# A change to a kernel

A Trainium2 kernel in raw Bass. Each change is traced through the code before it is run; then its result is given, and at the end why.

## The inputs

From the reference program:

~~~python
kernel_name = 'mk_gnn_preln_d2_gnn_r16_1deaf7'
~~~

The reference program's inputs, by name, type and shape:

~~~text
x: float32 [6250, 256]
src: int32 [100000]
dst: int32 [100000]
L0_gnn_Wp1: float32 [256, 256]
L0_gnn_bp1: float32 [256]
L0_gnn_Wm1: float32 [256, 512]
L0_gnn_bm1: float32 [256]
L0_gnn_Wm2: float32 [256, 512]
L0_gnn_bm2: float32 [256]
L0_gnn_Wm3: float32 [256, 512]
L0_gnn_bm3: float32 [256]
L0_gnn_ln2_g: float32 [256]
L0_gnn_ln2_b: float32 [256]
L0_gnn_ln3_g: float32 [256]
L0_gnn_ln3_b: float32 [256]
L1_gnn_Wq: float32 [256, 256]
L1_gnn_bq: float32 [256]
L1_gnn_Wk: float32 [256, 256]
L1_gnn_bk: float32 [256]
L1_gnn_Wv: float32 [256, 256]
L1_gnn_bv: float32 [256]
L1_gnn_Wo: float32 [256, 256]
L1_gnn_bo: float32 [256]
~~~

## The kernel

This version passes the check below. Parts that the changes do not touch are left out, as marked.

~~~python
from contextlib import ExitStack
import concourse.bass as bass
from concourse import mybir
F32, BF16, I32, I16 = mybir.dt.float32, mybir.dt.bfloat16, mybir.dt.int32, mybir.dt.int16
ALU, ACT, AX = mybir.AluOpType, mybir.ActivationFunctionType, mybir.AxisListType
P = 128
D = 256
KC = D // P
HEADS = 8
HD = D // HEADS
EPS = 1e-5
NEG = -1e30
FAR = 1_000_000.0
ACC = D + HEADS
KV = 2 * D
STATE = ACC + HEADS
SLOT = 4
R = 3
UN = 7
J = 9
C = 3
STEPS = J // C
UB = 3
W = 1024
COLS = W.bit_length() - 1
LEVELS = COLS + P.bit_length() - 1
NODES = 8192
class Count:
    def __init__(self, sem, start=0):
        self.sem, self.base = sem, start
    def of(self, i, u, per=UN):
        return self.base + (i * per + (u + 1))
    def close(self, n):
        self.base += n
class Chain:
    def __init__(self, eng, sem):
        self.eng, self.sem, self.base = eng, sem, 0
    def inc(self, ins):
        ins.then_inc(self.sem, 1)
        self.base += 1
        return self.base
    def link(self, ins):
        self.eng.wait_ge(self.sem, self.inc(ins))
def staged(eng, steps, un, stages):
    stages = [(delay, stage, rest[0] if rest else steps) for delay, stage, *rest in stages]
    turns = -(-max(delay + count for delay, _, count in stages) // un)
    def turn(i, active):
        for u in range(un):
            started = []
            for delay, stage, count in stages:
                d, uu = divmod(u - delay, un)
# ... lines 52 to 60 left out
def gnn_kernel(nc, x, src, dst, wp1, bp1, wm1, bm1, wm2, bm2, wm3, bm3, g2, b2, g3, b3,
               wq, bq, wk, bk, wv, bv, wo, bo, out):
    N, E = x.shape[0], src.shape[0]
# ... lines 64 to 66 left out
    NB = -(-(-(-E // P)) // J)
    NB = -(-NB // UB) * UB
    CH = NB * J
# ... lines 70 to 73 left out
    NBA = -(-(-(-RP // R)) // UB) * UB
    RP = NBA * R
    SL = RP * SLOT
# ... lines 77 to 93 left out
    with ExitStack() as top:
# ... lines 95 to 97 left out
        def sb(stack, name, shape, dt=F32):
            names[name] = names.get(name, 0) + 1
            return stack.enter_context(nc.sbuf_tensor(f"{name}_{names[name]}", shape, dt))
        def sem(name):
            return top.enter_context(nc.semaphore(name))
        X = sb(top, "X", [P, NT, D])
        pass_lists = sb(top, "pass_lists", [P, CH + 2 * J + CH])
        src_ix, reset = pass_lists[:, 0:CH + 2 * J].bitcast(I32), pass_lists[:, CH + 2 * J:CH + 2 * J + CH]
        dst_ix = sb(top, "dst_ix", [P, max(CH + 2 * J, SL + UB * R * SLOT)], I32)
# ... lines 107 to 111 left out
        fix_ix = sb(top, "fix_ix", [P, C], I32)
        row_fix_ix = sb(top, "row_fix_ix", [P, R], I32)
        flag = sb(top, "flag", [P, C])
# ... lines 115 to 126 left out
        trio = top.enter_context(nc.psum_tensor("trio", [P, 3 * 512], F32))
        wide = top.enter_context(nc.psum_tensor("wide", [P, 3 * 512], F32))
        tail = top.enter_context(nc.psum_tensor("tail", [P, 2 * 512], F32))
        bank = [t[:, n * 512:(n + 1) * 512] for t in (trio, wide) for n in range(3)] + [tail[:, n * 512:(n + 1) * 512] for n in range(2)]
        bank = bank[0:3] + [bank[6]] + bank[3:6] + [bank[7]]
# ... lines 132 to 146 left out
        RING = UB * STEPS
        s_in = [Count(sem(f"s_in{r}")) for r in range(RING)]
# ... lines 149 to 151 left out
        c_fold, c_state = Count(sem("c_fold")), Count(sem("c_state"))
# ... lines 153 to 163 left out
        TURNED = (0, 1, 0, 1, 0, 1, 0)
        PRODUCT = (0, 1, 2, 0, 1, 2, 1)
        def prior(u, ring):
            return next(v for v in range(u - 1, u - UN - 1, -1) if ring[v % UN] == ring[u])
        def ps_T(u):
            return bank[TURNED[u]][:, 0:D]
        def ps_T3(u):
            return bank[(0, 1, 3)[PRODUCT[u]]][:, 0:D]
        def ps_small(u):
            return bank[2 + 2 * PRODUCT[u]][:, 0:D]
        def ps_wide(u):
            return bank[3 + 2 * PRODUCT[u]][:, :]
# ... lines 176 to 230 left out
        class Marks:
            def __init__(self, st, order, CH, reset, fix, flag, space, chains):
                self.order, self.CH, self.reset, self.fix, self.flag, self.chains = order, CH, reset, fix, flag, chains
# ... lines 234 to 244 left out
            def pool(self, g):
                g.iota(self.jpi[:, :], [[1, self.chains], [self.chains, self.CH // self.chains]], base=0, channel_multiplier=0).then_inc(s_const, 1)
                g.iota(self.first_i[:, :], [[0, 1]], base=0, channel_multiplier=self.CH).then_inc(s_const, 1)
# ... lines 248 to 252 left out
            def vector(self, v):
# ... lines 254 to 257 left out
                own, fresh = chained(nearf[:, 1:CH + 1]), chained(neq[:, 0:CH])[:, :, 0]
# ... lines 259 to 264 left out
                chain.inc(v.tensor_scalar(self.reset[:, :], neq[:, 0:CH], NEG, None, ALU.mult))
                chain.link(v.tensor_scalar(jp[:, :], jp[:, :], FAR, None, ALU.add))
                chain.inc(v.memset(chained(self.reset[:, 0:CH])[:, :, 0], NEG))
                chain.link(v.scalar_tensor_tensor(out=jp[:, :], in0=neq[:, 1:CH + 1], scalar=-FAR, in1=jp[:, :],
                                                  op0=ALU.mult, op1=ALU.add))
                chain.inc(v.tensor_tensor(flag[:, :], own[:, :, 0], own[:, :, CH // chains - 1], ALU.not_equal))
# ... lines 271 to 276 left out
            def close(self):
                s_misc2.close(32)
        def norm_stages(v, a, of_y):
            def stats(i, u):
                at = chain.inc(v.bn_stats(stat[:, u, :], of_y(i, u)))
                yield
                hold(v, "vector", chain.sem, at)
                v.bn_aggr(mv[:, u, :], stat[:, u, :]).then_inc(c_stat.sem, 1)
            def recip(i, u):
                v.wait_ge(c_sd.sem, c_sd.of(i, u))
                tile = bass.ds(i * UN + u, 1)
                at = chain.inc(v.reciprocal(rstd[:, tile], sd[:, u:u + 1]))
                yield
                v.wait_ge(chain.sem, at)
                v.scalar_tensor_tensor(out=nmr[:, tile], in0=mv[:, u, 0:1], scalar=-1.0,
                                       in1=rstd[:, tile], op0=ALU.mult, op1=ALU.mult).then_inc(c_norm.sem, 1)
            def sqrt(i, u):
                a.wait_ge(c_stat.sem, c_stat.of(i, u))
                a.activation(sd[:, u:u + 1], mv[:, u, 1:2], ACT.Sqrt, bias=eps[:, 0:1]).then_inc(c_sd.sem, 1)
            return stats, recip, sqrt
        def project(weights, emit, stores, store_sp, per_out, now, later, beside=None, scatter=None, start=None):
            loaded = s_misc2.base + 16 * len(now)
            turned, banks = (ps_T3, PRODUCT) if len(weights) == 1 else (ps_T, TURNED)
            with scope() as st, block() as blk:
                h, hT = ring(st, "h"), ring(st, "hT")
                @blk.vector
                def _(v):
                    stats, recip, _ = norm_stages(v, None, lambda i, u: X[:, i * UN + u, :])
                    def arrived(i, u):
# ... lines 306 to 316 left out
                    stages = [(0, arrived if start else stats), (2, recip), (7, finish)]
                    if beside:
                        stages.append((12, lambda i, u: beside(v), 1))
                    staged(v, NT, UN, stages)
                @blk.scalar
                def _(a):
# ... lines 323 to 325 left out
                    def relu(i, u):
                        a.wait_ge(c_norm.sem, c_norm.of(i, u))
                        a.wait_ge(c_T.sem, c_T.of(i - 1, u))
                        a.activation(h[:, u, :], X[:, i * UN + u, :], ACT.Relu, bias=nmr[:, bass.ds(i * UN + u, 1)],
                                     scale=rstd[:, bass.ds(i * UN + u, 1)]).then_inc(c_h.sem, 1)
                    def evac(i, u):
                        a.wait_ge(c_T.sem, c_T.of(i, u))
                        a.wait_ge(c_mm.sem, c_mm.of(i - 1, u))
                        a.activation(hT[:, u, :], turned(u), ACT.Copy).then_inc(c_hT.sem, 1)
                    staged(a, NT, UN, [(1, sqrt), (3, relu), (5, evac)])
                @blk.tensor
                def _(pe):
                    def turn(i, u):
                        pe.wait_ge(c_h.sem, c_h.of(i, u))
                        pe.wait_ge(c_hT.sem, c_hT.of(i, prior(u, banks)))
                        for k in range(KC):
                            t = pe.transpose(turned(u)[:, k * P:(k + 1) * P], h[:, u, k * P:(k + 1) * P], ident[:, :])
# ... lines 343 to 384 left out
                        def store(i, u):
                            sp.wait_ge(c_out.sem, c_out.of(i, u))
                            store_sp(sp, i, u)
                        staged(sp, NT, UN, [(7, store)])
                        for u in range(UN):
                            sp.wait_ge(s_st[u].sem, s_st[u].base + (NT // UN) * 16 * stores)
            s_misc2.close(16 * len(now))
            for c in (c_stat, c_sd, c_norm, c_h, c_T, c_hT, c_mm, c_out):
                c.close(NT)
# ... lines 394 to 401 stand in the diff
                    if marks:
                        marks.pool(g)
                    side.start_pool(g)
                    def gather(i, b):
                        for k in range(J):
                            j, c = divmod(k, C)
                            r, at = b * STEPS + j, c * (CH // C) + (i * UB + b) * STEPS + j
# ... lines 409 to 415 stand in the diff
                def _(v):
# ... lines 417 to 442 stand in the diff
                    if marks:
                        marks.sync(sp)
                    side.sync(sp)
                    def store(i, b):
# ... lines 447 to 455 stand in the diff
                    for kept in s_kept:
                        sp.wait_ge(kept.sem, kept.base + (NB // UB) * 16)
                @blk.tensor
                def _(pe):
                    staged(pe, NB, UB, side.tensor(pe, *tiles.tensor(pe)))
                @blk.scalar
# ... lines 462 to 472 stand in the diff
                            if step < NB * STEPS - 1:
                                keep_state(step)
                        return stage
                    fill, evac = tiles.scalar(a)
# ... lines 477 to 484 stand in the diff
            if marks:
                marks.close()
            side.close()
            tiles.close()
        class LayerInput:
# ... lines 490 to 496 stand in the diff
                    v.tensor_tensor(U[:, i * UB + b, :], self.product, self.bias[:, :], ALU.add).then_inc(c_keep.sem, 1)
                def add_bias(i, b):
                    v.tensor_tensor(X[:, i * UB + b, :], X[:, i * UB + b, :], self.to_x[:, :], ALU.add)
                return [(1, keep, NT)] + ([(0, add_bias, NT)] if self.to_x is not None else [])
            def scalar(self, a):
                def relu(i, b):
                    a.wait_ge(c_T.sem, c_T.of(i - 1, b, UB))
                    a.activation(self.h[:, b, :], X[:, i * UB + b, :], ACT.Relu, bias=nmr[:, bass.ds(i * UB + b, 1)],
                                 scale=rstd[:, bass.ds(i * UB + b, 1)]).then_inc(c_h.sem, 1)
                def evac(i, b):
                    a.wait_ge(c_T.sem, c_T.of(i, b, UB))
                    a.activation(self.hT[:, :], self.turned, ACT.Copy).then_inc(c_hT.sem, 1)
# ... lines 509 to 514 left out
            def tensor(self, pe):
                def turn(i, b):
# ... lines 517 to 521 left out
                    for k in range(KC):
                        t = pe.transpose(self.turned[:, k * P:(k + 1) * P], self.h[:, b, k * P:(k + 1) * P], ident[:, :])
                    t.then_inc(c_T.sem, 1)
                def multiply(i, b):
                    pe.wait_ge(c_hT.sem, c_hT.of(i, b, UB))
                    for k in range(KC):
                        m = pe.matmul(self.product, self.hT[:, k * P:(k + 1) * P], self.w[:, k, :], start=(k == 0), stop=(k == KC - 1))
                    m.then_inc(c_mm.sem, 1)
                return (0, turn, NT), (1, multiply, NT)
            def close(self):
                for c in (c_T, c_hT, c_mm, c_keep):
                    c.close(NT)
                if self.from_x:
                    c_h.close(NT)
                else:
                    for b in range(UB):
                        s_tile[b].close(len(range(b, NT, UB)) * 16)
# ... lines 539 to 542 left out
        class Sort:
            def __init__(self, st):
# ... lines 545 to 552 left out
                self.before = sb(st, "before", [NT, P, 2])
# ... lines 554 to 572 left out
                assert self.cut <= NB and len(self.plan) - self.cut <= NB
                self.const0 = const_base[0]
                const_base[0] += 2
            def start_pool(self, g):
                g.iota(self.number[:, :], [[0, 1]], base=0, channel_multiplier=1).then_inc(s_const, 1)
# ... lines 578 to 581 left out
            def step(self, v, n, slot, second):
# ... lines 583 to 651 left out
            def cross(self, v, k, j, q, made, swaps):
                v.wait_ge(self.ready, made)
                v.wait_ge(self.swaps, swaps + 1)
                own = self.sign[:, j + 1:j + 2] if j == k - COLS - 1 else self.both[:, j:j + 1]
                v.scalar_tensor_tensor(out=self.full[1 - q][:, :], in0=self.full[q][:, :], scalar=own, in1=self.swapped,
# ... lines 657 to 685 left out
            def fillers(self, v, second):
                def slot(at):
                    def stage(i, b):
                        self.step(v, i * UB + b, at, second)
                    return stage
                return {1: [(0, slot(0))], 3: [(0, slot(1))], 5: [(0, slot(2))], 7: [(0, slot(3))], 8: [(0, slot(4))]}
        def divide(v, a, by, quot, rest, ti, tf):
# ... lines 693 to 700 left out
            for op, bound, step in ((ALU.is_lt, 0.0, -1.0), (ALU.is_ge, float(by), 1.0)):
                chain.link(v.tensor_scalar(tf, rest, bound, step, op, ALU.mult))
# ... lines 703 to 707 left out
        class Degrees:
            KEEP_AT = 7
            LOW = P // 2
            PER, RING = 11, 2
# ... lines 712 to 714 left out
            def __init__(self, st, sort):
                self.sort = sort
                self.HIGH = NT * P // self.LOW
                PER, RING = self.PER, self.RING
                sizes, start = [2 * PER * self.LOW] * RING + [2 * PER * self.HIGH] * RING, 0
                self.hot = sb(st, "hot", [P, max(sum(sizes), 2 * (5 * CH + 5))], BF16)
                parts = []
                for size in sizes:
                    parts.append(self.hot[:, start:start + size].rearrange("p (k l e) -> p k l e", k=PER, l=2))
# ... lines 724 to 730 stand in the diff
                HIGH, parts, start = self.HIGH, [], 0
                space = self.hot[:, :].bitcast(F32)
                for size in [2 * HIGH] + 15 * [NT]:
                    parts.append(space[:, start:start + size])
                    start += size
                self.f_sums, self.by_dst, self.by_src, self.f_has, ti, *sets = parts
                self.f_ti, self.f_tot, self.f_cum, self.f_stepped = ti.bitcast(I32), sets[0:3], sets[3:6], sets[6:10]
                self.f_first, = sets[10:]
                self.turned = bank[2][0:NT, 0:2 * P]
                self.upto = sb(st, "upto", [P, P])
                self.const0 = const_base[0]
                const_base[0] += 2
            def start_pool(self, g):
                self.sort.start_pool(g)
                g.iota(self.ti[:, 0:P], [[1, P]], base=0, channel_multiplier=0).then_inc(s_const, 1)
                g.affine_select(out=self.upto[:, :], in_=ones[:, :], compare_op=ALU.is_ge, fill=0.0, base=0,
                                pattern=[[1, P]], channel_multiplier=-1).then_inc(s_const, 1)
            def start(self, v):
                v.wait_ge(s_const, self.const0 + 2)
                chain.link(v.tensor_copy(self.iota, self.ti[:, 0:self.HIGH]))
                for n, key in enumerate((dst_ix, src_ix)):
                    chain.link(v.tensor_scalar(self.ti[:, :], key[:, 0:CH], self.LOW - 1, None, ALU.bitwise_and))
                    chain.link(v.tensor_copy(self.key_low[:, :, n], self.ti[:, :]))
                    chain.link(v.tensor_scalar(self.ti[:, :], key[:, 0:CH], self.LOW.bit_length() - 1, None, ALU.logical_shift_right))
                    chain.link(v.tensor_copy(self.key_high[:, :, n], self.ti[:, :]))
            def vector(self, v):
                def make(to, key, width, j):
                    def stage(i, b):
                        n = i * UB + b
# ... lines 760 to 766 stand in the diff
                                        key[:, n * self.PER:n * self.PER + some, :].rearrange("p k l -> p (k l)")[:, :, None].to_broadcast([P, 2 * some, width]),
                                        ALU.is_equal).then_inc(self.oh, 1)
                    return stage
                def perm(i, b):
                    self.sort.make_perm(v, i * UB + b - 20)
                fillers = {0: [(0, perm)], 4: [(0, make(self.high, self.key_high, self.HIGH, 1))]} | self.sort.fillers(v, False)
                fillers[1] = [(0, make(self.low, self.key_low, self.LOW, 0))] + fillers[1]
                found = self.find(v)
                def find(i, b):
# ... lines 776 to 779 left out
                for k in range(J):
                    fillers[k] = fillers.get(k, []) + [(0, find)]
                return fillers
            def product(self, n):
                return bank[2][:, n * NT:(n + 1) * NT]
# ... lines 785 to 791 left out
            def sum_up(self, pe):
                pe.wait_ge(s_dve.sem, s_dve.base + 2)
                for k, own in enumerate((self.by_dst, rows_own[:, :], self.by_src)):
                    pe.matmul(self.product(2 * k), self.upto[:, :], own, start=True, stop=True)
                    m = pe.matmul(self.product(2 * k + 1), ones[:, :], own, start=True, stop=True)
                m.then_inc(s_pe.sem, 1)
            def turn_ranks(self, pe):
                pe.wait_ge(s_dve.sem, s_dve.base + 3)
                for k, of_node in enumerate((self.f_cum[2], self.f_first)):
                    t = pe.transpose(self.turned[:, k * P:(k + 1) * P], of_node, ident[:, :])
# ... lines 802 to 807 left out
            def own_rows(self, v):
                v.wait_ge(s_pe.sem, s_pe.base + 1)
                for n, to in enumerate((self.by_dst, self.by_src)):
                    for half in range(2):
                        rows_of = slice(half * self.LOW, (half + 1) * self.LOW)
                        cols = slice(n * self.HIGH + half, (n + 1) * self.HIGH, 2)
# ... lines 814 to 827 left out
            def row_index(self, v, c, own, by, chains, none):
                chain.link(v.tensor_scalar(self.f_has, own, 0.0, None, ALU.is_gt))
                yield
                quot, rest, sub, step = self.f_stepped
                yield from divide(v, c, by, quot, rest, self.f_ti, sub)
                yield from divide(v, rest, by // chains, quot, step, self.f_ti, sub)
                chain.link(v.scalar_tensor_tensor(out=c, in0=step, scalar=chains - 1.0, in1=c, op0=ALU.mult, op1=ALU.add))
# ... lines 835 to 843 left out
            def place_nodes(self, v):
                v.wait_ge(s_pe.sem, s_pe.base + 2)
                for k, (own, none, dest) in enumerate(((self.by_dst, EMPTY, node_ix), (rows_own[:, :], NOROW, node_ix2), (self.by_src, 0, None))):
                    c, t = self.f_cum[k], self.f_tot[k]
                    chain.link(v.tensor_copy(t, self.product(2 * k + 1)))
# ... lines 849 to 853 left out
                    chain.link(v.tensor_tensor(c, self.product(2 * k), c, ALU.add))
# ... lines 855 to 864 left out
                    yield from self.row_index(v, c, own, *((CH, C), (RP, R))[k], none)
# ... lines 866 to 878 left out
            def keep_ranks(self, v):
                v.wait_ge(s_pe.sem, s_pe.base + 3)
                chain.link(v.tensor_copy(self.sort.before[:, :, :].rearrange("t p k -> t k p"), self.turned.rearrange("t (k p) -> t k p", k=2)))
# ... lines 882 to 910 left out
            def close(self):
                s_dve.close(4)
                s_pe.close(3)
        class Sorting:
# ... lines 915 to 921 left out
            def vector(self, v):
                return self.sort.fillers(v, True)
# ... lines 924 to 933 left out
            def close(self):
                pass
        class Spread:
            KEEP_AT = 7
            LOOK, FIND, TAKE, BEGIN = 1, 4, 7, 14
            def __init__(self, st, sort, fresh, node):
# ... lines 940 to 945 left out
                self.own_i, self.own, self.at = sb(st, "own_i", [P, 1], I32), sb(st, "own", [P, 1]), sb(st, "at", [P, 1], I32)
                self.value, self.iota = trio[:, 0:SL], wide[:, 0:SL]
# ... lines 948 to 951 left out
            def start_pool(self, g):
                g.iota(self.ti[:, :], [[1, SL]], base=0, channel_multiplier=0).then_inc(s_const, 1)
                g.iota(self.own_i[:, :], [[0, 1]], base=0, channel_multiplier=SL).then_inc(s_const, 1)
            def start(self, v):
                v.wait_ge(s_const, self.const0 + 2)
                chain.inc(v.tensor_copy(self.own[:, :], self.own_i[:, :]))
                chain.inc(v.memset(self.moved[:, 0:W // 2], 0.0))
                chain.inc(v.memset(self.b[:, 0:1], 0.0))
                self.need = chain.inc(v.tensor_copy(self.iota, self.ti[:, :]))
            def sync(self, sp):
                sp.dma_start(in_order.rearrange("(p w) o -> p (w o)", p=P), self.sort.full[0][:, :].bitcast(I32)).then_inc(self.stored, 16)
            def pool(self, g):
                def stage(i, b):
# ... lines 965 to 970 left out
                    if n == self.TAKE:
                        g.wait_ge(self.stored, 16)
                        g.wait_ge(self.found, 1)
                        g.indirect_dma_start(self.window[:, :], None, in_order, bass.IndirectOffsetOnAxis(self.at[:, 0:1], 0)).then_inc(self.taken, 16)
                return stage
            def vector(self, v):
                def find(i, b):
                    if i * UB + b == self.FIND:
                        v.wait_ge(self.looked, 16 * R)
                        v.wait_ge(chain.sem, self.need)
                        v.tensor_tensor(self.at[:, :], self.first[:, 0, 0:1], self.own[:, :], ALU.add).then_inc(self.found, 1)
                        chain.inc(v.tensor_copy(chain_ix[:, :], self.first[:, :, 1]))
                        chain.link(v.scalar_tensor_tensor(out=row_fresh, in0=self.node, scalar=float(N), in1=self.fresh, op0=ALU.is_lt, op1=ALU.mult))
                def slot(at):
                    def stage(i, b):
                        q = 2 * (i * UB + b - self.BEGIN) + at
# ... lines 987 to 996 left out
            def aim(self, v, q):
# ... lines 998 to 1003 left out
                if q == 0:
                    ins = v.tensor_scalar(ti, window, NODES.bit_length() - 1, None, ALU.logical_shift_right)
                elif q == 1:
                    ins = v.tensor_copy(a, ti)
                elif q == 2:
                    ins = v.tensor_tensor(b[:, 1:SL], a[:, 1:SL], a[:, 0:SL - 1], ALU.not_equal)
                elif q == 3:
                    ins = v.tensor_tensor(b, b, self.iota, ALU.mult)
                elif q == 4:
                    ins = v.tensor_tensor_scan(c, one, b, 0.0, ALU.mult, ALU.max)
                elif q == 5:
                    ins = v.tensor_tensor(ti, self.iota, c, ALU.subtract)
                elif q == 6:
                    ins = v.tensor_scalar(ti, ti, SLOT - 1, None, ALU.bitwise_and)
                elif q == 7:
                    ins = v.tensor_copy(a, ti)
                elif q == 8:
                    ins = v.tensor_scalar(b, a, 0.0, None, ALU.is_equal)
                elif q == 9:
                    ins = v.tensor_tensor_scan(c, one, b, 0.0, ALU.mult, ALU.add)
                elif q == 10:
                    ins = v.scalar_tensor_tensor(out=c, in0=c, scalar=float(SLOT), in1=a, op0=ALU.mult, op1=ALU.add)
                elif q == 11:
                    ins = v.tensor_scalar(ti, window, NODES - 1, None, ALU.bitwise_and)
                elif q == 12:
                    ins = v.tensor_scalar(a, ti, 1.0, None, ALU.add)
                elif q == 13:
                    ins = v.scalar_tensor_tensor(out=b, in0=c, scalar=-float(SLOT), in1=self.iota, op0=ALU.add, op1=ALU.subtract)
                elif q == 14:
                    ins = v.scalar_tensor_tensor(out=b, in0=b, scalar=float(NODES), in1=a, op0=ALU.mult, op1=ALU.add)
                elif q == 15:
                    ins = v.scalar_tensor_tensor(out=self.value, in0=c, scalar=float(SL + SLOT), in1=b, op0=ALU.is_lt, op1=ALU.mult)
                self.need = chain.inc(ins)
            def move(self, v, part, bit):
# ... lines 1038 to 1040 left out
                if part == 0:
                    ins = v.tensor_scalar(self.a[:, :], self.value, size, None, ALU.is_lt)
                elif part == 1:
                    ins = v.tensor_scalar(right, self.value, size, 0.0, ALU.subtract, ALU.max)
                elif part == 2:
                    ins = v.tensor_tensor(self.iota, self.a[:, :], self.value, ALU.mult)
                elif part == 3:
                    ins = v.tensor_tensor(self.value, self.iota, self.moved[:, W // 2 - d:W // 2 - d + SL], ALU.add)
                self.need = chain.inc(ins)
# ... lines 1050 to 1059 left out
            def close(self):
                pass
        class RowNodes:
            def __init__(self, space):
# ... lines 1064 to 1067 left out
                self.iota, self.all1, eq, gt, ge, ti = parts
# ... lines 1069 to 1071 left out
                self.total = bank[7][:, 0:RP]
                self.const0 = const_base[0]
                const_base[0] += 1
            def pool(self, g):
                g.iota(self.ti, [[1, RP]], base=0, channel_multiplier=0).then_inc(s_const, 1)
            def start(self, v):
                v.wait_ge(s_const, self.const0 + 1)
                chain.inc(v.memset(self.all1, 1.0))
                chain.link(v.tensor_copy(self.iota, self.ti))
            def vector(self, v):
                def make(i, u):
# ... lines 1083 to 1085 left out
                    for to, key, op, width in ((self.gt, end_row, ALU.is_gt, P), (self.eq, end_row, ALU.is_equal, P),
                                               (self.ge, end_col, ALU.is_ge, RP)):
                        v.tensor_scalar(to[:, u, :], self.iota[:, 0:width], key[:, tile], None, op).then_inc(self.made.sem, 1)
# ... lines 1089 to 1103 left out
        class Carry:
            def __init__(self, G, blocked, first):
                self.G, self.blocked, self.first, self.all = G, blocked, first, P * C
                room = G[0][:, :, :].rearrange("p k f -> p (k f)")
                self.last = G[UB - 1][:, J - C:J, :]
                self.made = room[:, 0:self.all]
                self.scanned = room[:, self.all:(1 + KC) * self.all].rearrange("p (k n) -> p k n", k=KC)
                self.found = room[:, (1 + KC) * self.all:(1 + KC) * self.all + C * D].rearrange("p (c f) -> p c f", c=C)
                self.carried = wide.rearrange("p (c x) -> p c x", c=C)[:, :, 0:D]
                self.m0 = s_misc.base
            def chains_of(self, ap):
                return ap.rearrange("p (n c) -> p c n", c=C)
            def tensor(self, pe):
                for k in range(KC):
                    for c in range(C):
                        t = pe.transpose(self.chains_of(bank[k][:, 0:self.all])[:, c, :], self.last[:, c, k * P:(k + 1) * P], ident[:, :])
                t.then_inc(s_pe.sem, 1)
                if self.first:
                    pe.wait_ge(s_dve.sem, s_dve.base + 1)
                    pe.matmul(bank[7][:, 0:self.all], ones[:, :], self.made, start=True, stop=True).then_inc(s_pe.sem, 1)
                pe.wait_ge(s_dve.sem, s_dve.base + self.first + 1)
                for c in range(C):
# ... lines 1126 to 1129 left out
            def vector(self, v):
                chain.link(v.memset(self.scanned[:, :, 0:1], NEG))
                if self.first:
                    chain.link(pass_flags(v, flag, self.made, C))
                    v.sem_inc(s_dve.sem, 1)
                    v.wait_ge(s_pe.sem, s_pe.base + 2)
                    chain.link(v.tensor_scalar(self.blocked[:, :], bank[7][:, 0:self.all], NEG, None, ALU.mult))
                else:
                    v.wait_ge(s_pe.sem, s_pe.base + 1)
                for k in range(KC):
                    chain.inc(v.tensor_tensor_scan(self.scanned[:, k, 1:self.all], self.blocked[:, 0:self.all - 1], bank[k][:, 0:self.all - 1], NEG, ALU.add, ALU.max))
# ... lines 1141 to 1143 left out
                v.wait_ge(s_misc.sem, self.m0 + 16 * C)
                chain.link(v.tensor_tensor(self.found, self.carried, self.found, ALU.max))
                v.sem_inc(s_dve.sem, 1)
            def pool(self, g):
                for c in range(C):
# ... lines 1149 to 1151 left out
                for c in range(C):
                    g.indirect_dma_start(hist, bass.IndirectOffsetOnAxis(fix_ix[:, c:c + 1], 0), self.found[:, c, :], None,
                                         bounds_check=EMPTY - 1, oob_is_err=False).then_inc(s_misc.sem, 16)
                g.wait_ge(s_misc.sem, self.m0 + 32 * C)
            def close(self):
                s_pe.close(2 + self.first)
                s_dve.close(2 + self.first)
                s_misc.close(32 * C)
# ... lines 1160 to 1171 left out
        class Clear:
# ... lines 1173 to 1175 left out
            def sync(self, sp):
# ... lines 1177 to 1183 left out
                return [(0, clear, NBA), (NB - 1, await_clear, 1)]
            def scalar(self, a):
                return []
        class Ahead:
            LOADED, PUT, EVERY = 40, 50, 3
            def __init__(self, sort, side):
                self.given = [x[:, :].rearrange("p (k n) -> p k n", k=KC)[:, :, 0:D] for x in sort.full]
                self.bias = [x[:, 0:D] for x in sort.half]
                self.loads = [(self.given[0], chunks(wq)), (self.given[1], chunks(wk)), (w_kv[:, :, D:KV], chunks(wv)),
                              (self.bias[0], rows(bq)), (self.bias[1], rows(bk)), (v_kv[:, D:KV], rows(bv))]
                self.arrived, self.keys_stored = sem("ahead_arrived"), side.stored
# ... lines 1195 to 1197 left out
            def sync(self, sp):
                def load(i, b):
                    sp.wait_ge(self.keys_stored, 16)
                    for dest, source in self.loads:
                        sp.dma_start(dest, source).then_inc(self.arrived, 16)
                return [(self.LOADED, load, 1)]
            def scalar(self, a):
                def move(to, given, scale):
                    def stage(i, b):
                        a.wait_ge(self.arrived, 16 * len(self.loads))
# ... lines 1208 to 1210 left out
        def combine(G, U, w, gain, bias, to_table, carry, beside=None):
            residual = gain is not None
            with scope() as st, block() as blk:
# ... lines 1214 to 1221 left out
                def turned(u):
# ... lines 1223 to 1226 left out
                def _(v):
# ... lines 1228 to 1243 left out
                    def scale(i, u):
                        v.wait_ge(c_z.sem, c_z.of(i, u))
                        at = chain.inc(v.tensor_tensor(o[:, u, :], o[:, u, :], gain[:, :], ALU.mult))
                        yield
                        v.wait_ge(chain.sem, at)
                        if to_table:
                            v.tensor_tensor(o[:, u, :], o[:, u, :], bias[:, :], ALU.add).then_inc(c_out.sem, 1)
                        else:
                            v.tensor_tensor(X[:, i * UN + u, :], o[:, u, :], X[:, i * UN + u, :], ALU.add).then_inc(c_out.sem, 1)
                    stages = [(5, join)]
# ... lines 1254 to 1261 left out
                def _(a):
                    _, _, sqrt = norm_stages(None, a, None)
                    def evac(i, u):
                        a.wait_ge(c_T.sem, c_T.of(i, u))
                        a.wait_ge(c_mm.sem, c_mm.of(i - 1, u))
                        a.activation(hT[:, u, :], turned(u), ACT.Copy).then_inc(c_hT.sem, 1)
# ... lines 1268 to 1323 left out
        def combine_project(G, U, w, gain, carry, sort, beside):
# ... lines 1325 to 1327 left out
            c_stat2, c_sd2, c_norm2, c_h2, c_turned, c_xT, c_both, c_sent = (
                sem("fused_" + n) for n in ("stat", "sd", "norm", "h", "turned", "xT", "both", "sent"))
            with scope() as st, block() as blk:
# ... lines 1331 to 1334 left out
                def turned(t):
# ... lines 1336 to 1356 left out
                def _(v):
                    stats, recip, _ = norm_stages(v, None, lambda i, u: y[:, u, :])
                    carry.vector(v)
                    def join(i, u):
                        v.wait_ge(c_mm.sem, c_mm.of(i, u))
                        v.wait_ge(c_z.sem, c_z.of(i - 1, u))
                        at = chain.inc(v.tensor_tensor(y[:, u, :], small(i * UN + u), U[:, i * UN + u, :], ALU.add))
                        yield
                        v.wait_ge(s_cur[u].sem, s_cur[u].base + (i * 16 + 16))
                        v.wait_ge(chain.sem, at)
# ... lines 1367 to 1371 left out
                    def scale(i, u):
                        v.wait_ge(c_z.sem, c_z.of(i, u))
                        at = chain.inc(v.tensor_tensor(o[:, u, :], o[:, u, :], gain[:, :], ALU.mult))
                        yield
                        v.wait_ge(chain.sem, at)
                        v.tensor_tensor(X[:, i * UN + u, :], o[:, u, :], X[:, i * UN + u, :], ALU.add).then_inc(c_out.sem, 1)
                    def stats_x(i, u):
                        v.wait_ge(c_out.sem, c_out.of(i, u))
                        at = chain.inc(v.bn_stats(stat2[:, u, :], X[:, i * UN + u, :]))
                        yield
                        v.wait_ge(chain.sem, at)
                        v.bn_aggr(mv2[:, u, :], stat2[:, u, :]).then_inc(c_stat2, 1)
                    def recip_x(i, u):
                        t = i * UN + u
                        v.wait_ge(c_sd2, t + 1)
                        at = chain.inc(v.reciprocal(rstd[:, t:t + 1], sd2[:, u:u + 1]))
                        yield
                        v.wait_ge(chain.sem, at)
# ... lines 1390 to 1403 left out
                def _(a):
                    _, _, sqrt = norm_stages(None, a, None)
                    def evac(i, u):
                        a.wait_ge(c_T.sem, c_T.of(i, u))
                        a.wait_ge(c_mm.sem, c_mm.of(i - 1, u))
                        a.activation(hT[:, u, :], turned(i * UN + u), ACT.Copy).then_inc(c_hT.sem, 1)
# ... lines 1410 to 1414 left out
                    def sqrt_x(i, u):
                        a.wait_ge(c_stat2, i * UN + u + 1)
                        a.activation(sd2[:, u:u + 1], mv2[:, u, 1:2], ACT.Sqrt, bias=eps[:, 0:1]).then_inc(c_sd2, 1)
                    def relu(i, u):
# ... lines 1419 to 1422 left out
                        a.activation(h[:, t % AT, :], X[:, t, :], ACT.Relu, bias=nmr[:, t:t + 1], scale=rstd[:, t:t + 1]).then_inc(c_h2, 1)
                    def evac_x(i, u):
# ... lines 1425 to 1428 left out
                        a.activation(xT[:, t % AT, :], turned_x(t), ACT.Copy).then_inc(c_xT, 1)
# ... lines 1430 to 1482 left out
        def attention_pass(st, state, empty):
# ... lines 1484 to 1506 left out
            with block() as blk:
                @blk.gpsimd
                def _(g):
                    for r in range(R):
                        g.indirect_dma_start(begun[:, r, :], None, qtab, bass.IndirectOffsetOnAxis(chain_ix[:, r:r + 1], 0)).then_inc(s_begun, 16)
                    def gather(i, b):
# ... lines 1513 to 1515 left out
                        for k in range(R * SLOT):
                            at = (k % R * NBA + n) * SLOT + k // R
                            g.indirect_dma_start(kvs[n % KB][:, k, :], None, kvtab, bass.IndirectOffsetOnAxis(dst_ix[:, at:at + 1], 0)).then_inc(s_kv[n % KB], 16)
                    staged(g, NBA, UB, [(0, gather)])
                @blk.vector
                def _(v):
                    chain.link(v.memset(state[UB - 1][:, :, :], 0.0))
                    at = {}
                    def waits(of, n):
                        if n >= 0:
                            v.wait_ge(chain.sem, at[of, n])
# ... lines 1527 to 1560 left out
                        keep("before", n, v.tensor_tensor(s[:, SLOT, :, :], state[(b - 1) % UB][:, :, ACC:STATE],
                                                          reset_of[:, :, n:n + 1].to_broadcast([P, R, HEADS]), ALU.add))
# ... lines 1563 to 1576 left out
                    def put_second(i, b):
                        waits("put", i * UB + b)
                        v.tensor_tensor(state[b][:, :, 0:D], held[:, :, 0:D], pairs[:, 1, :, :], ALU.add).then_inc(c_batch.sem, 1)
# ... lines 1580 to 1613 left out
                def _(sp):
# ... lines 1615 to 1619 left out
                    def store(i, b):
                        n = i * UB + b
                        sp.wait_ge(c_batch.sem, c_batch.of(i, b, UB))
                        sp.dma_start(ahist_p[:, bass.ds(n * R, R), :], state[b][:, :, :]).then_inc(s_hs[b].sem, 16)
# ... lines 1624 to 1632 left out
        def carry_attention(state):
            last = state[UB - 1]
            G8 = P // HEADS
            ALL = P * R
            with ExitStack() as st, block() as blk:
# ... lines 1638 to 1645 left out
                add = sb(st, "add", [P, R, ACC])
                turned = [bank[k][:, 0:ALL] for k in range(4)]
# ... lines 1648 to 1653 left out
                def _(pe):
                    pe.wait_ge(s_dve.sem, s_dve.base + 1)
                    for r in range(R):
                        ins = (last[:, r, 0:P], last[:, r, P:2 * P], wide_z[:, 0, r, :, :].rearrange("p a b -> p (a b)"),
# ... lines 1658 to 1660 left out
                    pe.matmul(bank[7][:, 0:ALL], ones[:, :], made[:, :], start=True, stop=True).then_inc(s_pe.sem, 1)
# ... lines 1662 to 1732 left out
        def finish(w, bias):
            with ExitStack() as st, block() as blk:
# ... lines 1735 to 1738 left out
                def _(v):
                    def divide(i, u):
                        v.wait_ge(s_gat[u].sem, s_gat[u].base + (i * 16 + 16))
                        at = chain.inc(v.reciprocal(rz[:, u, :], pool[:, u, D:ACC]))
                        yield
                        v.wait_ge(chain.sem, at)
# ... lines 1745 to 1747 left out
                    def join(i, u):
                        v.wait_ge(c_mm.sem, c_mm.of(i, u))
                        v.wait_ge(s_st[u].sem, s_st[u].base + i * 16)
                        at = chain.inc(v.tensor_tensor(o[:, u, :], ps_small(u), bias[:, :], ALU.add))
                        yield
                        v.wait_ge(chain.sem, at)
# ... lines 1754 to 1756 left out
                def _(a):
                    def evac(i, u):
                        a.wait_ge(c_T.sem, c_T.of(i, u))
                        a.wait_ge(c_mm.sem, c_mm.of(i - 1, u))
                        a.activation(hT[:, u, :], ps_T3(u), ACT.Copy).then_inc(c_hT.sem, 1)
# ... lines 1762 to 1817 left out
        with scope() as l0:
            U = sb(l0, "U", [P, NT, D])
            with scope() as t:
# ... lines 1821 to 1828 left out
                def emit1(v, i, u):
                    at = chain.inc(v.tensor_tensor(o[:, u, :], ps_small(u), v_p1[:, :], ALU.add))
                    yield
                    v.wait_ge(chain.sem, at)
# ... lines 1833 to 1837 left out
            with scope() as g:
                G = [sb(g, f"G{b}", [P, J, D]) for b in range(UB)]
# ... lines 1840 to 1856 left out
        with scope() as l1:
            with scope() as a:
                state = [sb(a, f"state{b}", [P, R, STATE]) for b in range(UB)]
# ... lines 1860 to 1885 left out
~~~

## The check

Each version is built for the chip and then run in the instruction-level simulator with its race detector on. The run must end, and the outputs must be finite and agree with the reference within bounds. A version can fail by a data race, a semaphore race, a deadlock, NaN or inf, wrong values, a read of memory that it has not written, or a refusal by the build. The simulator fills memory that was never written with NaN and refuses most reads of bytes that still belong to an earlier tile.

## Change 1, to the kernel above

~~~diff
--- before.py
+++ after.py
@@ -394,8 +394,7 @@
             for c in s_st:
                 c.close((NT // UN) * 16 * stores)
         def max_pass(G, side, tiles, marks=None, ahead=None):
-            state = bank[3][:, 0:2 * D].rearrange("p (c f) -> p c f", c=2)
-            state2 = bank[6][:, D:2 * D]
+            state = tail[:, 0:C * D]
             with block() as blk:
                 @blk.gpsimd
                 def _(g):
@@ -409,7 +408,7 @@
                             if c == 0 and i:
                                 g.wait_ge(s_kept[r].sem, s_kept[r].base + i * 16)
                             if i == 0 and r == RING - 1 and c == 0:
-                                g.wait_ge(c_state.sem, c_state.base + 2)
+                                g.wait_ge(c_state.sem, c_state.base + 1)
                             g.indirect_dma_start(G[b][:, k, :], None, tab, bass.IndirectOffsetOnAxis(src_ix[:, at:at + 1], 0)).then_inc(s_in[r].sem, 16)
                     staged(g, NB, UB, [(0, gather), (0, side.pool(g))])
                 @blk.vector
@@ -417,26 +416,19 @@
                     if marks:
                         marks.vector(v)
                     side.start(v)
-                    v.memset(G[UB - 1][:, J - C:J, :], 0.0).then_inc(c_fold.sem, 2)
-                    def fold(k):
+                    v.memset(G[UB - 1][:, J - C:J, :], 0.0).then_inc(c_fold.sem, 1)
+                    def fold(j):
                         def stage(i, b):
-                            j, c = divmod(k, C)
                             step = (i * UB + b) * STEPS + j
-                            if c == 0:
-                                arrived = s_in[b * STEPS + j]
-                                v.wait_ge(arrived.sem, arrived.base + (i + 1) * (16 * C))
-                            if c != 1:
-                                v.wait_ge(c_state.sem, c_state.base + 2 * step + (2 if c else 1))
-                            at = c * (CH // C) + step
-                            ins = v.scalar_tensor_tensor(out=G[b][:, k, :], in0=state2 if c == 2 else state[:, c, :], scalar=reset[:, at:at + 1],
-                                                         in1=G[b][:, k, :], op0=ALU.add, op1=ALU.max)
-                            if c:
-                                ins.then_inc(c_fold.sem, 1)
+                            arrived, rows_in = s_in[b * STEPS + j], G[b][:, j * C:(j + 1) * C, :].rearrange("p c f -> p (c f)")
+                            v.wait_ge(arrived.sem, arrived.base + (i + 1) * (16 * C))
+                            v.wait_ge(c_state.sem, c_state.base + step + 1)
+                            v.tensor_tensor(rows_in, state, rows_in, ALU.max).then_inc(c_fold.sem, 1)
                         return stage
                     fillers, own = side.vector(v), {side.KEEP_AT: tiles.vector(v)}
                     stages = []
                     for k in range(J):
-                        stages += [(0, fold(k))] + fillers.get(k, []) + own.get(k, [])
+                        stages += ([(0, fold(k // C))] if k % C == 0 else []) + fillers.get(k, []) + own.get(k, [])
                     staged(v, NB, UB, stages)
                 @blk.sync
                 def _(sp):
@@ -447,9 +439,9 @@
                         for j in range(STEPS):
                             step = (i * UB + b) * STEPS + j
                             if step < NB * STEPS - 1:
-                                sp.wait_ge(c_state.sem, c_state.base + 2 * (step + 2))
+                                sp.wait_ge(c_state.sem, c_state.base + step + 2)
                             else:
-                                sp.wait_ge(c_fold.sem, c_fold.base + 2 * (step + 2))
+                                sp.wait_ge(c_fold.sem, c_fold.base + step + 2)
                             sp.dma_start(hist_p[:, step * C:(step + 1) * C, :], G[b][:, j * C:(j + 1) * C, :]).then_inc(s_kept[b * STEPS + j].sem, 16)
                     staged(sp, NB, UB, tiles.sync(sp) + [(0, store)] + (ahead.sync(sp) if ahead else []))
                     side.last_sync(sp)
@@ -462,11 +454,11 @@
                 def _(a):
                     def keep_state(step):
                         n, j = divmod(step, STEPS)
-                        of = G[n % UB][:, j * C:(j + 1) * C, :]
-                        a.wait_ge(c_fold.sem, c_fold.base + 2 * step + 3)
-                        a.activation(state, of[:, 0:2, :], ACT.Copy).then_inc(c_state.sem, 1)
-                        a.wait_ge(c_fold.sem, c_fold.base + 2 * step + 4)
-                        a.activation(state2, of[:, 2, :], ACT.Copy).then_inc(c_state.sem, 1)
+                        a.wait_ge(c_fold.sem, c_fold.base + step + 2)
+                        for c in range(C):
+                            at = c * (CH // C) + step + 1
+                            ins = a.activation(state[:, c * D:(c + 1) * D], G[n % UB][:, j * C + c, :], ACT.Identity, bias=reset[:, at:at + 1])
+                        ins.then_inc(c_state.sem, 1)
                     def keep_step(j):
                         def stage(i, b):
                             step = (i * UB + b) * STEPS + j
@@ -477,8 +469,8 @@
                     keep_state(-1)
                     staged(a, NB, UB, [(0, keep_step(0))] + side.scalar(a, evac) + fill + [(0, keep_step(j)) for j in range(1, STEPS)]
                            + (ahead.scalar(a) if ahead else []))
-            c_fold.close(2 * NB * STEPS + 2)
-            c_state.close(2 * NB * STEPS)
+            c_fold.close(NB * STEPS + 1)
+            c_state.close(NB * STEPS)
             for r in range(RING):
                 s_in[r].close(NB // UB * 16 * C)
                 s_kept[r].close(NB // UB * 16)
@@ -490,7 +482,7 @@
             def __init__(self, st, w, bias, from_x, to_x=None):
                 self.w, self.bias, self.from_x, self.to_x = w, bias, from_x, to_x
                 self.h, self.hT = sb(st, "h", [P, UB, D]), sb(st, "hT", [P, D])
-                self.turned, self.product = bank[7][:, 0:D], bank[7][:, D:2 * D]
+                self.turned, self.product = bank[6][:, 0:D], bank[6][:, D:2 * D]
             def vector(self, v):
                 def keep(i, b):
                     v.wait_ge(c_mm.sem, c_mm.of(i, b, UB))
@@ -724,7 +716,7 @@
                     start += size
                 self.low, self.high = parts[:RING], parts[RING:]
                 self.key_low, self.key_high = (sb(st, n, [P, CH, 2], BF16) for n in ("key_low", "key_high"))
-                self.iota = bank[6][:, 0:self.HIGH]
+                self.iota = sb(st, "iota", [P, self.HIGH])[:, :]
                 self.sums = bank[2][:, 0:2 * self.HIGH]
                 self.oh, self.mm = sem("deg_oh"), sem("deg_mm")
                 self.ti = sort.full[1][:, 0:CH].bitcast(I32)
@@ -760,7 +752,7 @@
                         if n >= self.BATCHES:
                             return
                         some = min(self.PER, CH - n * self.PER)
-                        v.wait_ge(c_state.sem, c_state.base + 2 * (n * STEPS + j) + 2)
+                        v.wait_ge(c_state.sem, c_state.base + n * STEPS + j + 1)
                         if n >= self.RING:
                             v.wait_ge(self.mm, n - self.RING + 1)
                         v.tensor_tensor(to[n % self.RING][:, 0:some, :, :].rearrange("p k l e -> p (k l) e"), self.iota[:, None, 0:width].to_broadcast([P, 2 * some, width]),
~~~

### Trace

1. Hunks in order.
- Header of `max_pass`: `state` becomes `tail[:, 0:C * D]`, 768 fp32 columns; `state2` goes.
- Gather: the first-turn wait on `c_state` becomes +1.
- Vector block: memset increments `c_fold` by 1; three `scalar_tensor_tensor` per step become one `tensor_tensor` max over 768 columns; `fold` is emitted at k = 0, 3, 6.
- Store: waits rescaled to `step + 2`.
- Scalar: `keep_state` does three `ACT.Identity` with bias `reset[:, at:at + 1]`, one increment.
- Closes: `NB * STEPS + 1` and `NB * STEPS`.
- `LayerInput`: `turned`, `product` go from `bank[7]` to `bank[6]`.
- `Degrees.iota`: from PSUM `bank[6]` to a new SBUF tensor.
- `Degrees.make`: `c_state` wait rescaled.

2. Bank map. The first list is trio 0-2, wide 0-2, tail 0-1. After `bank = bank[0:3] + [bank[6]] + bank[3:6] + [bank[7]]`, bank[3] is tail 0, bank[4..6] are wide 0..2, bank[7] is tail 1. The new state covers all of bank[3] and columns 0:256 of bank[7]. `LayerInput` left bank[7] for wide 2, which `state2` and `Degrees.iota` left. Among the printed users inside `max_pass`, the tail pair now belongs to the state alone. `Carry` uses bank[7] and `wide`, and its methods come with its own block rather than the pass's.

3. Semaphore counts, first trips. The memset makes `c_fold` 1. `keep_state(-1)` waits for -1 + 2 = 1; divmod(-1, 3) is (-1, 2), so it reads G[2], rows 6..8, exactly the memset rows `J - C:J`. `c_state` becomes 1. Fold of step 0 waits for 0 + 1 = 1, and `c_fold` becomes 2. `keep_state(0)` waits for 2 and raises `c_state` to 2. Fold of step 1 waits for 2. The cycle advances by one each way, so it does not lock.

4. Middle and last trip. Step 10 (n = 3, b = 0, j = 1): fold waits `c_state` 11, raises `c_fold` to 12; `keep_state(10)` waits 12. The last step, L = NB*STEPS - 1, has no `keep_state`, by `if step < NB * STEPS - 1`. `c_fold` ends at 1 + NB*STEPS and `c_state` at 1 + NB*STEPS - 1 = NB*STEPS. Both closes match.

5. Are G slots recycled too early? The store of step s waits `c_state` s + 2, the value after `keep_state(s)` has read the rows; the last waits `c_fold` L + 2. A refill at i > 0 waits `s_kept[r]`. At i = 0 only ring slot 8 (b = 2, j = 2) holds the zero rows; its c = 0 gather waits `c_state` 1, after ACT read them. The c = 1 and c = 2 gathers are issued behind that wait on the same queue. Closed.

6. Arrival: `s_in[b*STEPS + j]` receives 3 gathers of 16 per turn, and the fold waits for (i + 1)*48 before touching any of three chains. The old code used the same total at c = 0.

7. Is the reset applied to the right step? The old fold of step s added `reset` at c*(CH/C) + s to the state. The new copy made after step s uses index s + 1, consumed by fold s + 1. For s = -1 the index is c*(CH/C), and the maximum is c*(CH/C) + NB*STEPS - 1, inside the chain because CH/C = NB*STEPS. Identity with bias gives in + bias, so the values agree. NEG does not accumulate, since the state is rebuilt from G each time.

8. New reader of `reset`: ACT. Who orders DVE's writes before it? In `Marks.vector`, the `tensor_scalar` write is counted by `chain.inc`, and the following `chain.link` waits for the full count. The memset at chain starts is likewise counted before the next `chain.link`. DVE therefore waits for both writes before issuing the G memset that raises `c_fold`, and ACT waits for `c_fold`. With `marks` None, earlier blocks wrote it. Closed, though lines 271 to 276 are left out.

9. Three activations, one increment on the third. The Trainium skill's PSUM page says the ScalarE queue is strict FIFO and that an engine-attached update fires on completion; the third completing follows the first two. In the other direction, ACT rewrites state only after `c_fold` shows the fold has finished reading. Each activation writes 256 fp32: chain 0 and 1 in tail 0, chain 2 in tail 1, none straddling. No DVE access to those banks overlaps: the fold waits for the third write.

10. Operand legality. `tensor_tensor` has one PSUM input and one SBUF input; the PSUM page allows at most one from PSUM. The operand spans two contiguous banks, which the advanced page permits for a read. `rows_in` merges three contiguous rows of G, 768 columns, in place. The bias is a [P, 1] fp32 SBUF operand. PSUM writes are fp32.

11. `LayerInput` in bank[6]: `turned` 0:256, `product` 256:512, the same shape inside one bank as before, with the same `c_T`, `c_hT`, `c_mm` waits. Who else touches wide 2? `Degrees.iota` no longer. `Spread` declares `self.iota = wide[:, 0:SL]`, and it runs beside a tiles object, since it has `KEEP_AT`. If SL exceeds 1024, `iota` reaches wide 2 and the transposes would overwrite it. SL = RP * SLOT, and the start of RP is in left-out lines, so the size is not printed.

12. Can passing code bound SL? Before, ACT wrote `state2` in wide 2 every step, while `Spread.aim` and `move` worked on `iota` from DVE. The printed `Degrees.make` had a `c_state` wait that kept its bank[6] reads apart from those writes; the printed part of `Spread` shows none, with lines 987 to 996 left out. An `iota` in wide 2 would then probably have met `state2` as a bank conflict. That points to SL at most 1024 but does not prove it. The place stays the main doubt. `Sort.swapped` is also unprinted.

13. `Degrees.iota` in SBUF: `start` writes it with `chain.link(v.tensor_copy(self.iota, ...))` over all HIGH columns before any `make`. `make` reads `self.iota[:, None, 0:width]`; HIGH covers both widths if LOW = 64 is not larger than HIGH, as the old slice also needed. Both inputs are SBUF tensors on 128 partitions, so they start in the same quadrant. Growth is 4*HIGH bytes, at most 1 KiB since `sums` fits 2*HIGH in a bank; the total cannot be formed.

14. The `make` wait: low at k = 1 asks n*3 + 1, already met by fold(0); high at k = 4 asks n*3 + 2, already met by fold(1) at k = 3. No new blocking.

15. Weighing: the counts, reset indices and orderings close. The riskiest new access is the PE writing wide 2 beside `Spread.iota`; for the reset read by ACT, `chain.link` closes it. A conflict in wide 2 would come first as a race if SL passes 1024, but printed lines do not establish that. The forecast is a pass.

Verdict before the run: it passes the check (chance of passing: 72 in 100).

### Result

The version passed the check. It also gave the right result on a Trainium2 chip.

## Why change 1 passed

A near version failed with a data race:

~~~text
PsumBankConflict: PSUM bank conflict (core 0): Activation WRITE(tail) and the earlier DVE READ(tail) both use PSUM bank 7, partitions 0-31, and nothing orders them: the earlier instruction is DVE instruction #320 and engine Activation is only synchronized with DVE instructions through #319.
Prior Instruction I-4357 : DVE TensorTensor wait:S[c_state]>=1 out=[dt.bfloat16@hot_1_set:[[7840, 128], [1, 1408]]] in=[dt.float32@tail_set+768:[[1024, 128], [0, 22], [1, 64]], dt.bfloat16@key_low_1_set:[[1566, 128], [1, 22], [0, 64]]] op=AluOpType.is_equal  update:S[deg_oh]++1
[cut]
~~~

From that version to this one:

~~~diff
--- before.py
+++ after.py
@@ -717,5 +717,5 @@
                 self.low, self.high = parts[:RING], parts[RING:]
                 self.key_low, self.key_high = (sb(st, n, [P, CH, 2], BF16) for n in ("key_low", "key_high"))
-                self.iota = bank[7][:, D:D + self.HIGH]
+                self.iota = sb(st, "iota", [P, self.HIGH])[:, :]
                 self.sums = bank[2][:, 0:2 * self.HIGH]
                 self.oh, self.mm = sem("deg_oh"), sem("deg_mm")
~~~

The new state fills `tail[:, 0:C * D]`, 768 columns: all of the first tail bank and 256 columns of the second. The easiest break is a second user of those banks on DVE. `Degrees.make` reads `self.iota` on DVE, at k = 1 and k = 4, after the fold at k = 0 and k = 3 has already incremented `c_fold`. `keep_state` waits only for that increment, so nothing holds ACT back until the later read ends.

The near version shows it. Its `self.iota = bank[7][:, D:D + self.HIGH]` starts at tail column 768, the message's `tail_set+768`: columns disjoint from the state, same bank. The fold is likely #319, up to which ACT is synchronized; the named read is #320, unordered with ACT's write. The rule, from the PSUM page, is that two engines must be kept apart by bank and quadrant, not by address.

Here `sb(st, "iota", [P, self.HIGH])[:, :]` puts iota in SBUF, so the read leaves PSUM. In the passing kernel iota shared `bank[6]` with `state2`, but the fold at c = 2 came after each `make` on DVE, and ACT's next `state2` write waited for that fold's increment. The single fold per step removed that cover.

The trace in hindsight. The forecast was right. Step 2 decided it, giving the tail banks to the state alone among printed users; step 13 closes iota's SBUF write and operands. Step 12 is incomplete: besides the `c_state` wait, the old reads were protected by the c = 2 fold that followed `make`. No step names the loss of that cover, the reason iota may not share a state bank; the weighing ranks wide 2 instead. Step 12's bound on SL is a guess and step 11 rests on left-out lines; the pass settles that no conflict in wide 2 was met in this run. Step 8 leaves lines 271 to 276 open in the same way. The recounted semaphore totals, `NB * STEPS + 1` and `NB * STEPS`, hold.

To carry over. When several increments per step are merged into one earlier increment, list every later read on that engine that the dropped increments covered, and check each against the other engine's PSUM writes by bank and quadrant, not by column.
